# A change to a kernel

A Trainium2 kernel in raw Bass. Each change is traced through the code before it is run; then its result is given, and at the end why.

## The inputs

From the reference program:

~~~python
kernel_name = 'mk_sandwich_d1_jaxref_r4_e963f2'
_drawn_inputs = setup_inputs
def setup_inputs(seed: int=0):
    np.random.seed(seed)
    _w = jnp.asarray
    def _L0_attn_setup():
        import jax, jax.numpy as jnp
        import numpy as np
        NUM_HEADS = 32
        HIDDEN = 512
        HEAD_DIM = HIDDEN // NUM_HEADS
        BATCH = 2
        SEQ = 512
        STD = 0.02
        def _split_heads(x):
            b, s, _ = x.shape
            return x.reshape(b, s, NUM_HEADS, HEAD_DIM).transpose(0, 2, 1, 3)
        key = jax.random.key(seed)
        ks = jax.random.split(key, 9)
        def w(k):
            return jax.random.normal(k, (HIDDEN, HIDDEN), dtype=jnp.float32) * STD
        return {'hidden_states': jax.random.normal(ks[0], (BATCH, SEQ, HIDDEN), dtype=jnp.float32), 'Wq': w(ks[1]), 'bq': jnp.zeros((HIDDEN,), jnp.float32), 'Wk': w(ks[2]), 'bk': jnp.zeros((HIDDEN,), jnp.float32), 'Wv': w(ks[3]), 'bv': jnp.zeros((HIDDEN,), jnp.float32), 'Wo': w(ks[4]), 'bo': jnp.zeros((HIDDEN,), jnp.float32)}
    _L0_attn_in = _L0_attn_setup()
    def _L0_ffn_setup():
        import jax, jax.numpy as jnp
        import numpy as np
        B, S, H, I = (1, 64, 512, 1536)
        def _quantized_matmul(x, w, scale):
            wq = w.astype(jnp.float8_e4m3fn).astype(x.dtype)
            y = jnp.einsum('bsi,io->bso', x, wq)
            return y * scale
        key = jax.random.key(seed)
        ks = jax.random.split(key, 7)
        return {'x': jax.random.normal(ks[0], (B, S, H), dtype=jnp.float32), 'gate_w': jax.random.normal(ks[1], (H, I), dtype=jnp.float32) * 0.02, 'up_w': jax.random.normal(ks[2], (H, I), dtype=jnp.float32) * 0.02, 'down_w': jax.random.normal(ks[3], (I, H), dtype=jnp.float32) * 0.02, 'gate_scale': jax.random.uniform(ks[4], (I,), dtype=jnp.float32, minval=0.5, maxval=1.5), 'up_scale': jax.random.uniform(ks[5], (I,), dtype=jnp.float32, minval=0.5, maxval=1.5), 'down_scale': jax.random.uniform(ks[6], (H,), dtype=jnp.float32, minval=0.5, maxval=1.5)}
    _L0_ffn_in = _L0_ffn_setup()
    _d = {'L0_attn_hidden_states': _L0_attn_in['hidden_states'], 'L0_attn_Wq': _L0_attn_in['Wq'], 'L0_attn_bq': _L0_attn_in['bq'], 'L0_attn_Wk': _L0_attn_in['Wk'], 'L0_attn_bk': _L0_attn_in['bk'], 'L0_attn_Wv': _L0_attn_in['Wv'], 'L0_attn_bv': _L0_attn_in['bv'], 'L0_attn_Wo': _L0_attn_in['Wo'], 'L0_attn_bo': _L0_attn_in['bo'], 'L0_ffn_gate_w': _L0_ffn_in['gate_w'], 'L0_ffn_up_w': _L0_ffn_in['up_w'], 'L0_ffn_down_w': _L0_ffn_in['down_w'], 'L0_ffn_gate_scale': _L0_ffn_in['gate_scale'], 'L0_ffn_up_scale': _L0_ffn_in['up_scale'], 'L0_ffn_down_scale': _L0_ffn_in['down_scale']}
    _x0 = _d['L0_attn_hidden_states']
    _d['L0_attn_hidden_states'] = jax.random.normal(jax.random.fold_in(jax.random.key(seed), 1), (8, 512, 512), dtype=_x0.dtype)
    del _x0
    return _d
def setup_inputs(seed=0):
    import zlib
    import numpy as np
    out = dict(_drawn_inputs(seed))
    spreads = {'L0_attn_bq': (0.0, 0.8),
     'L0_attn_bk': (0.0, 0.8),
     'L0_attn_bv': (0.0, 0.1),
     'L0_attn_bo': (0.0, 0.1)}
    factors = {'L0_attn_Wq': 2.875, 'L0_attn_Wk': 2.825}
    for name, (base, spread) in spreads.items():
        noise = np.random.default_rng([zlib.crc32(name.encode()), seed]).standard_normal(out[name].shape)
        drawn = base * np.exp(spread * noise) if base else spread * noise
        out[name] = jnp.asarray(drawn.astype(out[name].dtype))
    for name, factor in factors.items():
        out[name] = (out[name] * factor).astype(out[name].dtype)
    return out
~~~

## The kernel

This version passes the check below. Parts that the changes do not touch are left out, as marked.

~~~python
# ... lines 1 to 4 stand in the diff
F32R = mybir.dt.float32r
F16 = mybir.dt.float16
BF16 = mybir.dt.bfloat16
I32 = mybir.dt.int32
ALU = mybir.AluOpType
ACT = mybir.ActivationFunctionType
AX = mybir.AxisListType
P = 128
NH = 32
D = 16
GH = 4
# ... lines 16 to 18 left out
LEAD = 7
# ... lines 20 to 22 left out
def aggregate(dve, n, T, width, stats, mean, spread, varpe, stat_done, step_done):
    dve.wait_ge(stat_done, n * T + T)
    dve.tensor_tensor(spread[:, 0, :], stats[:, :, 1], stats[:, :, 4], ALU.add).then_inc(step_done, 1)
    dve.tensor_tensor(spread[:, 1, :], stats[:, :, 1], stats[:, :, 4], ALU.subtract).then_inc(step_done, 1)
    dve.tensor_tensor(spread[:, 2, :], stats[:, :, 2], stats[:, :, 5], ALU.add).then_inc(step_done, 1)
    dve.wait_ge(step_done, n * AGGR + 2)
    dve.tensor_scalar(mean[:], spread[:, 0, :], 0.5, None, ALU.mult).then_inc(step_done, 1)
    dve.tensor_tensor(varpe[:], spread[:, 1, :], spread[:, 1, :], ALU.mult).then_inc(step_done, 1)
    dve.wait_ge(step_done, n * AGGR + 5)
    dve.scalar_tensor_tensor(varpe[:], varpe[:], width / 4.0, spread[:, 2, :], ALU.mult, ALU.add).then_inc(step_done, 1)
    dve.wait_ge(step_done, n * AGGR + 6)
    dve.tensor_scalar(varpe[:], varpe[:], 1.0 / width, EPS, ALU.mult, ALU.add).then_inc(step_done, 1)
def layer(nc, x, Wq, bq, Wk, bk, Wv, bv, Wo, bo, gate_w, up_w, down_w, gate_s, up_s, down_s, out):
    with ExitStack() as ctx:
# ... lines 37 to 66 stand in the diff
    qk_rest = sb("qk_rest", [P, S])
    v_one = sb("v_one", [P, T, NH, 2 * D])
# ... lines 69 to 82 stand in the diff
    cps = ps("contexts", [P, S])
    side = ps("side", [P, S])
    w_in = {n: sem(f"w{n}_in") for n in "qkvo"}
    b_in = sem("biases_in")
    w_split = sem("w_split")
# ... lines 88 to 96 left out
    ln_rstd = {n: sem(f"ln_{n}_rstd") for n in ("in", "out")}
    xn_ready = sem("xn_ready")
    side_full = sem("side_full")
    side_free = sem("side_free")
# ... lines 101 to 103 left out
    rot_free = sem("rot_free")
    qk_h = sem("qk_high_ready")
    qk_m = sem("qk_middle_ready")
    qk_l = sem("qk_low_ready")
# ... lines 108 to 113 left out
    pv_done = sem("contexts_added")
# ... lines 115 to 124 left out
    rows_out = sem("rows_out")
    PROBS0, PV0, ODD0, SHUF0, OUT0 = 2, 2, 1, 1, 16
    def unit(h):
        return [("t", h // GH - 1)] * (h % GH == 0 and h > 0) + [("s", h // GH, h % GH, qc) for qc in range(T)] * (h < NH)
    rot_items = [item for h in range(NH + 1) for item in unit(h)]
    rot_at = {item: i for i, item in enumerate(rot_items)}
    ROT = len(rot_items)
    assert ROT % 2 == 0
    def rot_step(n):
        h = n + LEAD
        if h < NH:
            return [(i, 0) for i in unit(h)]
        return [(("t", G - 1), 0)] * (h == NH) + [(i, 1) for i in unit(h - NH)]
    ahead = [("x", t) for t in range(T)] + [("q", 0), ("k", 0), ("q", 1), ("k", 1), ("v", 0), ("v", 1), ("v", 2)]
# ... lines 139 to 141 left out
    side_items = ahead + [i for n, i in sorted(side_steps.items()) if i not in ahead]
    side_at = {item: i for i, item in enumerate(side_items)}
    SIDE = len(side_items)
    def of_next(item, n):
        return 1 if item in ahead and n >= 14 else 0
    fill_steps = {(4 * g - 11) % STEPS: g for g in range(G)}
    def filled(n, g):
        return (n * (G // SETS) + g // SETS + 1) * FILL
# ... lines 150 to 156 stand in the diff
            dst = probs[:, slot]
            if n == "o":
                v = W.rearrange("(o e j d) n -> j e d o n", o=O, e=2, j=GH)
                for j in range(GH):
                    for e in range(2):
                        lo = 32 * j + D * e
                        sp.dma_start(dst[lo:lo + D, :, :], v[j, e]).then_inc(w_in[n], 16)
# ... lines 164 to 167 left out
        load_weight("q", Wq, 0)
        load_weight("k", Wk, 1)
        load_x(0)
        for i, bias in enumerate((bq, bk)):
            v = bias.rearrange("(o g h d) -> g d h o", o=O, g=2, h=GH)
            for g in range(2):
                for d in range(D):
                    lo = 64 * g + GH * d
                    sp.dma_start(b_qk[lo:lo + GH, i, :], v[g, d], allow_slow_non_contiguous=True).then_inc(b_in, 16)
        sp.dma_start(bv_rows[:], bv.partition_broadcast(P)).then_inc(b_in, 16)
        sp.dma_start(bo_rows[:], bo.partition_broadcast(P)).then_inc(b_in, 16)
        sp.wait_ge(w_split, 1)
        load_weight("v", Wv, 0)
        sp.wait_ge(w_split, 2)
        load_weight("o", Wo, 1)
        def fill(n, g):
            half = slice(64 * (g % 2), 64 * (g % 2) + 64)
            sp.wait_ge(qk_l, (n * O + g // 2) * 2 + 2)
# ... lines 186 to 194 left out
        def send_rows(n, t):
            sp.wait_ge(r_ready, n * T + t + 1)
            sp.dma_start(middle[n, t * P:t * P + P, :], y[:, t, :]).then_inc(rows_out, 16)
        def load_residual(n, t):
            if t >= 2:
                sp.wait_ge(r_ready, n * T + t - 1)
            sp.dma_start(x_res[:, t % 2, :], x[(n + B - 1) % B, t * P:t * P + P, :]).then_inc(res_in[t % 2], 16)
# ... lines 202 to 208 left out
        with sp.Fori(0, B) as b:
            for n in range(STEPS):
                if n % T == 1:
# ... lines 212 to 215 left out
                    sp.wait_ge(st_full, (b * STEPS + max(n - 1, 1)) * 2)
# ... lines 217 to 219 left out
                if n == 6:
                    load_residual(b, 0)
                    load_residual(b, 1)
                if n == 15:
                    load_residual(b, 2)
                    load_residual(b, 3)
                    send_rows(b, 0)
                    send_rows(b, 1)
                if n == 19:
                    send_rows(b, 2)
                    send_rows(b, 3)
                    sp.wait_ge(side_full, (b + 1) * SIDE + side_at[("x", T - 1)] + 1)
# ... lines 232 to 246 stand in the diff
        pool.wait_ge(const_a, 1)
        pool.affine_select(out=ident[:], in_=ident[:], compare_op=ALU.not_equal, fill=1.0, base=0,
                           pattern=[[-1, P]], channel_multiplier=1).then_inc(const_a, 1)
        pool.memset(minus_half[:], -0.5).then_inc(const_a, 1)
        pool.memset(q_st[:], 0.0).then_inc(const_a, 1)
        pool.memset(k_st[:], 0.0).then_inc(const_a, 1)
        pool.memset(v_one[:], 1.0).then_inc(const_a, 1)
        pool.memset(cT_h[:].bitcast(F32), 0.0).then_inc(const_a, 1)
        pool.memset(cT_l[:].bitcast(F32), 0.0).then_inc(const_a, 1)
        pool.memset(ctx_raw[:], 0.0).then_inc(const_a, 1)
        pool.memset(den[:], 1.0).then_inc(const_a, 1)
# ... lines 258 to 260 left out
        def inverse_std(name, n):
            a = norms[name]
            pool.wait_ge(ln_step[name], (n + 1) * AGGR)
            pool.tensor_tensor(a["rstd"][:], a["varpe"][:], minus_half[:], ALU.pow).then_inc(ln_rstd[name], 1)
        def project_low(n, what, o):
            i = (n * O + o) * 2 + "qk".index(what)
            part = 3 * "qk".index(what)
            pool.wait_ge(qk_m, i + 1)
            pool.tensor_tensor(qkT[:, part + 2, :], qk_rest[:], qkT[:, part + 1, :], ALU.subtract).then_inc(qk_l, 1)
        def normalise(k, o, last_use):
# ... lines 271 to 273 left out
            pool.tensor_tensor(cT_h[:, o, :], ctx_raw[:], den[:], ALU.mult).then_inc(c_h, 1)
            pool.wait_ge(c_h, k + 1)
            pool.tensor_tensor(ctx_raw[:], ctx_raw[:], den[:], ALU.mult).then_inc(c_norm, 1)
            pool.wait_ge(c_norm, k + 1)
            pool.tensor_tensor(cT_l[:, o, :], ctx_raw[:], cT_h[:, o, :].bitcast(F32), ALU.subtract).then_inc(c_l, 1)
        def add_residual(n, t):
            pool.wait_ge(yn_ready, n * T + t + 1)
            pool.wait_ge(res_in[t % 2], (n * 2 + t // 2 + 1) * 16)
            pool.tensor_tensor(y[:, t, :], y[:, t, :], x_res[:, t % 2, :], ALU.add).then_inc(r_ready, 1)
        inverse_std("in", 0)
        for item in ahead:
            if item[0] in "qk":
                project_low(0, *item)
        with pool.Fori(0, B) as b:
            for n in range(STEPS):
                if n == 1:
                    normalise(b * O, O - 1, None)
                if n % 8 == 1 and n > 1:
                    o = n // 8 - 1
                    normalise(b * O + 1 + o, o, b * SIDE + side_at[("o", T - 1)] + 1 if o == 0 else None)
# ... lines 294 to 297 left out
                if n == 10:
                    inverse_std("out", b)
                if n in (13, 14):
                    for t in (0, 1) if n == 13 else (2,):
                        add_residual(b, t)
# ... lines 303 to 309 stand in the diff
    def _(act):
        act.sem_inc(p_full, PROBS0)
        act.preload_act_table_set("natural_log_exp_and_others")
        for i, n in enumerate("qkvo"):
            if n == "q":
# ... lines 315 to 317 left out
            for c in range(KC):
                src, dst = probs[:, i % 2, c, :], w_h[n][:, c, :]
                if n in "qk":
                    src = src.rearrange("p (a h d) -> p a d h", h=GH, d=D)
                    dst = dst.rearrange("p (a d h) -> p a d h", h=GH, d=D)
                act.copy(dst, src).then_inc(w_high, 1)
        act.wait_ge(b_in, 16 * (4 * D + 2))
        act.mul(b_qk[:, 0, :], b_qk[:, 0, :], float(D) ** -0.5).then_inc(b_scaled, 1)
        act.wait_ge(b_scaled, 1)
        def side_high(n, item):
# ... lines 328 to 330 left out
            act.wait_ge(side_full, n * SIDE + side_at[item] + 1)
            if what == "x":
                act.copy(xT_h[:, :, i * P:i * P + P], side[:].rearrange("p (c t) -> p c t", c=KC)).then_inc(xTh, 1)
# ... lines 334 to 340 left out
            act.activation(qkT[:, part, :], side[:], ACT.Identity, bias=b_qk[:, part // 3, i:i + 1]).then_inc(qk_h, 1)
        def side_middle(n, item):
            what, i = item
            if what in "qk":
                part = 3 * "qk".index(what)
                act.wait_ge(side_free, n * SIDE + side_at[item] + 1)
                act.copy(qkT[:, part + 1, :], qk_rest[:]).then_inc(qk_m, 1)
        def contexts_even(b, o):
            act.wait_ge(pv_done, PV0 + b * STEPS + (2 * o + 1) * T)
            act.wait_ge(c_l, b * O + o + 1)
            act.mul(ctx_raw[:], cps[:], half_mask[:, 0:1]).then_inc(c0_out, 1)
            act.mul(den[:], cps[:], half_mask[:, 1:2]).then_inc(c0_out, 1)
        def invert(k):
            act.wait_ge(den_sh, SHUF0 + k)
            act.activation(den[:], den[:], ACT.Ln).then_inc(den_ln, 1)
            act.wait_ge(den_ln, k + 1)
            act.activation(den[:], den[:], ACT.Exp, scale=-1.0).then_inc(den_rec, 1)
        act.wait_ge(const_v, 1)
        act.wait_ge(const_a, CONSTS)
        for item in ahead:
            side_high(0, item)
            side_middle(0, item)
        with act.Fori(0, B) as b:
            for n in range(STEPS):
# ... lines 365 to 368 left out
                if n == 1:
                    invert(b * O)
                if n % 8 == 1 and n > 1:
                    invert(b * O + n // 8)
                for u in range(2):
                    act.wait_ge(st_full, (b * STEPS + n) * 2 + u + 1)
                    act.wait_ge(pv_done, PV0 + b * STEPS + n - 1)
                    act.activation(probs[:, n % 2, 2 * u:2 * u + 2, :], work[:, 2 * u:2 * u + 2, :], ACT.Exp).then_inc(p_full, 1)
                if before:
                    side_middle(b + of_next(before, n - 1), before)
# ... lines 379 to 384 stand in the diff
        dve.tensor_reduce(half_mask[:], ident[:].rearrange("p (j e d) -> p e j d", j=GH, e=2), AX.XY, ALU.add).then_inc(const_v, 1)
        dve.sem_inc(c1_out, ODD0)
        dve.sem_inc(den_sh, SHUF0)
        dve.wait_ge(w_in["q"], 16)
        dve.tensor_scalar(probs[:, 0], probs[:, 0], float(D) ** -0.5, None, ALU.mult).then_inc(q_scaled, 1)
        dve.wait_ge(q_scaled, 1)
        for i, n in enumerate("qkvo"):
            for c in range(KC):
                dve.wait_ge(w_high, i * KC + c + 1)
                src, high, dst = probs[:, i % 2, c, :], w_h[n][:, c, :].bitcast(F32), w_l[n][:, c, :]
                if n in "qk":
                    src = src.rearrange("p (a h d) -> p a d h", h=GH, d=D)
                    high, dst = (a.rearrange("p (a d h) -> p a d h", h=GH, d=D) for a in (high, dst))
                last = dve.tensor_tensor(dst, src, high, ALU.subtract)
            last.then_inc(w_split, 1)
        def stats(name, rows, t):
            dve.bn_stats(norms[name]["stats"][:, t, :], rows[:, t, :]).then_inc(ln_stat[name], 1)
        def moments(name, n):
            a = norms[name]
            aggregate(dve, n, T, H, a["stats"], a["mean"], a["spread"], a["varpe"], ln_stat[name], ln_step[name])
        def normalise(name, rows, done, n):
            dve.wait_ge(ln_rstd[name], n + 1)
            for t in range(T):
                dve.tensor_scalar(rows[:, t, :], rows[:, t, :], norms[name]["mean"][:, t:t + 1],
                                  norms[name]["rstd"][:, t:t + 1], ALU.subtract, ALU.mult).then_inc(done, 1)
        def take(n, item, b=None):
            what, i = item
            at = n * SIDE + side_at[item]
            if what == "x":
                dve.wait_ge(xTh, n * T + i + 1)
                toks = slice(i * P, i * P + P)
                dve.tensor_tensor(xT_l[:, :, toks], side[:].rearrange("p (c t) -> p c t", c=KC),
                                  xT_h[:, :, toks].bitcast(F32), ALU.subtract).then_inc(side_free, 1)
            elif what == "v":
                dve.wait_ge(side_full, at + 1)
                if b is not None:
                    dve.wait_ge(pv_done, PV0 + n * STEPS + i - T + 1)
                for e in range(2):
                    dst = v_one[:, i].rearrange("p (a e j) w -> p e a j w", e=2, j=GH)[:, e, :, :, e * D:e * D + D]
                    src, bias = (a.rearrange("p (a e j d) -> p e a j d", e=2, j=GH, d=D)[:, e] for a in (side[:], bv_rows[:]))
                    dve.tensor_tensor(dst, src, bias, ALU.add).then_inc((v_half, side_free)[e], 1)
            elif what == "o":
                take_out(at, n, i)
            else:
# ... lines 429 to 431 left out
                if not (isinstance(k, int) and k == 0):
                    dve.wait_ge(qk_l, k)
                dve.scalar_tensor_tensor(qk_rest[:], side[:], b_qk[:, part // 3, i:i + 1], qkT[:, part, :],
                                         ALU.add, ALU.subtract).then_inc(side_free, 1)
        def take_out(at, n, t):
            dve.wait_ge(side_full, at + 1)
            dve.wait_ge(rows_out, OUT0 + n * T * 16)
            dve.tensor_tensor(y[:, t, :], side[:], bo_rows[:], ALU.add).then_inc(side_free, 1)
        def reduce_maxima(n, item):
# ... lines 441 to 443 left out
            if item[0] == "s":
                _, g, j, qc = item
                dve.tensor_reduce(maxima[:, g % 2, j * T + qc:j * T + qc + 1], bank[:], AX.X, ALU.max).then_inc(rot_free, 1)
# ... lines 447 to 456 left out
            dve.tensor_tensor(max_rest[:], rows, max_part[:, g % 2, 0, :], ALU.subtract).then_inc(rot_free, 1)
            dve.wait_ge(rot_free, at + 1)
            dve.tensor_copy(max_part[:, g % 2, 1, :], max_rest[:]).then_inc(max_step, 1)
            dve.wait_ge(max_step, k * 2 + 2)
            dve.tensor_tensor(max_part[:, g % 2, 2, :], max_rest[:], max_part[:, g % 2, 1, :], ALU.subtract).then_inc(max_ready, 1)
        def contexts_odd(b, o):
            k = b * O + o
            dve.wait_ge(pv_done, PV0 + b * STEPS + (2 * o + 2) * T)
            dve.wait_ge(c0_out, (k + 1) * 2)
            dve.scalar_tensor_tensor(den[:], cps[:], half_mask[:, 0:1], den[:], ALU.mult, ALU.add).then_inc(c1_out, 1)
            dve.wait_ge(c1_out, ODD0 + k * 2 + 1)
            dve.scalar_tensor_tensor(ctx_raw[:], cps[:], half_mask[:, 1:2], ctx_raw[:], ALU.mult, ALU.add).then_inc(c1_out, 1)
            dve.stream_shuffle(den[:], den[:], [(i + D) % 32 for i in range(32)]).then_inc(den_sh, 1)
# ... lines 470 to 478 left out
        for h in range(LEAD):
            for item in unit(h):
                reduce_maxima(0, item)
        with dve.Fori(0, B) as b:
            for n in range(STEPS):
                first, *others = rot_step(n)
                reduce_maxima(b + first[1], first[0])
                if n - 1 in side_steps:
                    item = side_steps[n - 1]
                    take(b + of_next(item, n - 1), item, b)
                    if item[0] == "o":
                        dve.wait_ge(side_free, b * SIDE + side_at[item] + 1)
                        stats("out", y, item[1])
# ... lines 492 to 495 left out
                if n in (1, 2):
                    stats("in", x_rows, 2 * (n - 1))
                    stats("in", x_rows, 2 * (n - 1) + 1)
# ... lines 499 to 502 left out
                if n == 9:
                    moments("out", b)
                if n == 11:
                    normalise("out", y, yn_ready, b)
                if n % 8 == 0 and n:
# ... lines 508 to 518 stand in the diff
        pe.sem_inc(pv_done, PV0)
        pe.sem_inc(rows_out, OUT0)
        pe.wait_ge(const_a, CONSTS)
        pe.wait_ge(w_split, 4)
        def product(out, left, right, first, last):
            for i, (a, c) in enumerate(((0, 0), (1, 0), (0, 1))):
                mm = pe.matmul(out, left[a], right[c], start=first and i == 0, stop=last and i == 2)
            return mm
        def side_piece(at, n, item, c):
            what, i = item
            if c == 0 and not (isinstance(at, int) and at == 0):
                pe.wait_ge(side_free, at)
            toks = slice(i * P, i * P + P)
            if what == "x":
                if c == 0:
                    pe.wait_ge(xn_ready, n * T + i + 1)
                mm = pe.transpose(side[:, c * P:c * P + P], x_rows[:, i, c * P:c * P + P], ident[:])
            elif what in "qk":
                mm = product(side[:], (w_h[what][:, c, toks], w_l[what][:, c, toks]),
                             (xT_h[:, c, :], xT_l[:, c, :]), c == 0, c == KC - 1)
            elif what == "v":
                mm = product(side[:], (xT_h[:, c, toks], xT_l[:, c, toks]),
                             (w_h["v"][:, c, :], w_l["v"][:, c, :]), c == 0, c == KC - 1)
            else:
                if c == 0:
                    pe.wait_ge(c_l, n * O + 1)
                mm = product(side[:], (cT_h[:, c, toks], cT_l[:, c, toks]),
# ... lines 546 to 548 left out
        def rot_item(n, item):
            at = n * ROT + rot_at[item]
            bank = rot[rot_at[item] % 2]
            if not (isinstance(at, int) and at < 2):
                pe.wait_ge(rot_free, at - 1)
            if item[0] == "s":
                _, g, j, qc = item
# ... lines 556 to 559 left out
            else:
                pe.wait_ge(rot_free, at)
                mm = pe.transpose(bank[0:GH * T, 0:P], maxima[:, item[1] % 2, :], ident[:])
            mm.then_inc(rot_full, 1)
        def scores(b, n, u):
            g, c = divmod(n, T)
            pe.wait_ge(p_full, PROBS0 + (b * STEPS + n) * 2 + u - 1)
# ... lines 567 to 572 left out
        def contexts(b, n):
            g, c = divmod(n, T)
            pe.wait_ge(p_full, PROBS0 + (b * STEPS + n + 1) * 2)
            if g == 0:
                pe.wait_ge(side_free, b * SIDE + side_at[("v", c)] + 1)
            if c == 0:
                pe.wait_ge(*((c0_out, (b * O + g // 2 + 1) * 2) if g % 2 else (c1_out, ODD0 + (b * O + g // 2) * 2)))
# ... lines 580 to 582 left out
            mm.then_inc(pv_done, 1)
# ... lines 584 to 589 left out
        with pe.Fori(0, B) as b:
            for n in range(STEPS):
# ... lines 592 to 598 left out
                def piece(c):
                    if side_item:
                        side_piece(later * SIDE + side_at[side_item], later, side_item, c)
# ... lines 602 to 610 left out
                piece(1)
                quarter(4)
                piece(2)
                piece(3)
            contexts(b, STEPS - 1)
# ... lines 616 to 647 stand in the diff
    xT_h = sb("xT_high_ffn", [P, KC, S], F16)
    xT_l = sb("xT_low_ffn", [P, KC, S], F16)
    gate = sb("gate", [P, 2, S])
    fuse = sb("fuse", [P, 2, S])
    fuse_h = sb("fuse_high", [P, 2, S], F32R)
    fuse_l = sb("fuse_low", [P, 2, S], F32R)
    norms = {n: {k: sb(f"{k}_{n}_ffn", s) for k, s in (("stats", [P, T, 6]), ("mean", [P, T]), ("spread", [P, 3, T]),
# ... lines 655 to 670 stand in the diff
    ln_step = {n: sem(f"ln_{n}_step_ffn") for n in ("in", "out")}
    ln_rstd = {n: sem(f"ln_{n}_rstd_ffn") for n in ("in", "out")}
    xn_ready = sem("xn_ready_ffn")
    xT_full = sem("xT_in_ring")
    xTh = sem("xT_high_ready_ffn")
# ... lines 676 to 679 left out
    fh = sem("fuse_high_ready")
    fl = sem("fuse_low_ready")
    down_done = sem("down_added")
    y_ready = sem("y_ready_ffn")
# ... lines 684 to 716 stand in the diff
        def end_rows(n):
            sp.dma_start(x_res[:], middle[n + 1].rearrange("(t p) h -> p t h", p=P)).then_inc(res_in, 16)
# ... lines 719 to 729 stand in the diff
        end_rows(B - 1)
        sp.wait_ge(rows_out, B * T * 16)
# ... lines 732 to 772 stand in the diff
                act.mul(xT_h[:, c, :], ring[:, c // 2, c % 2, :], XS).then_inc(xTh, 1)
        def batch(b, first):
            for f in range(F):
# ... lines 776 to 782 stand in the diff
                if not first or f >= 2:
                    act.wait_ge(down_done, k - 1)
# ... lines 785 to 792 stand in the diff
        with act.Fori(1, B) as b:
# ... lines 794 to 818 stand in the diff
                    dve.wait_ge(*y_at[t])
                dve.bn_stats(norms[name]["stats"][:, t, :], rows[:, t, :]).then_inc(ln_stat[name], 1)
        def moments(name, n):
            a = norms[name]
            aggregate(dve, n, T, H, a["stats"], a["mean"], a["spread"], a["varpe"], ln_stat[name], ln_step[name])
        def normalise(name, rows, done, n):
            dve.wait_ge(ln_rstd[name], n + 1)
            for t in range(T):
                dve.tensor_scalar(rows[:, t, :], rows[:, t, :], norms[name]["mean"][:, t:t + 1],
                                  norms[name]["rstd"][:, t:t + 1], ALU.subtract, ALU.mult).then_inc(done, 1)
        def add_residual(n):
            dve.wait_ge(res_in, (n + 1) * 16)
            for t in range(T):
                dve.wait_ge(yn_ready, n * T + t + 1)
                dve.tensor_tensor(y[:, t, :], y[:, t, :], x_res[:, t, :], ALU.add).then_inc(r_ready, 1)
        def x_low(n):
            for c in range(KC):
                dve.wait_ge(xTh, n * KC + c + 1)
                dve.scalar_tensor_tensor(xT_l[:, c, :], ring[:, c // 2, c % 2, :], XS, xT_h[:, c, :],
                                         ALU.mult, ALU.subtract).then_inc(xTl, 1)
        y_at = [None] * T
        def batch(b, first):
            for f in range(F):
# ... lines 842 to 848 stand in the diff
                    normalise("out", y, yn_ready, b - 1)
                    add_residual(b - 1)
                if f == 3:
                    dve.wait_ge(x_in, (b + 2) * 16)
                    stats("in", x_rows)
# ... lines 854 to 861 left out
                dve.scalar_tensor_tensor(fuse[:, f % 2, :], ring[:, f % 2, 1, :], us[:, f:f + 1], gate[:, f % 2, :],
                                         ALU.mult, ALU.mult).then_inc(fused, 1)
            x_low(b + 1)
            dve.wait_ge(down_done, (b + 1) * F)
            if not first:
                dve.wait_ge(rows_out, b * T * 16)
            for t in range(T):
                dve.tensor_tensor(y[:, t, :], acc[:, t, :], ds_rows[:], ALU.mult).then_inc(y_ready, 1)
                y_at[t] = (y_ready, b * T + t + 1)
            stats("out", y)
# ... lines 872 to 882 stand in the diff
        with dve.Fori(1, B) as b:
            batch(b, False)
        moments("out", B - 1)
        normalise("out", y, yn_ready, B - 1)
        add_residual(B - 1)
    @block.tensor
    def _(pe):
        def transposes(n, half, first):
            if half == 0:
                pe.wait_ge(xn_ready, (n + 1) * T)
            if not first:
                pe.wait_ge(fused, n * F - 1 + half)
            for c in (2 * half, 2 * half + 1):
                for t in range(T):
                    mm = pe.transpose(ring[:, half, c % 2, t * P:t * P + P], x_rows[:, t, c * P:c * P + P], ident[:])
                mm.then_inc(xT_full, 1)
# ... lines 899 to 905 stand in the diff
                pe.wait_ge(fused, k - 1)
            for w, weight in enumerate((gate_q, up_q)):
                for c in range(KC):
                    for i, part in enumerate((xT_h, xT_l)):
                        mm = pe.matmul(ring[:, f % 2, w, :], weight[:, c, f * P:f * P + P], part[:, c, :],
                                       start=(c == 0 and i == 0), stop=(c == KC - 1 and i == 1))
# ... lines 912 to 918 stand in the diff
            for t in range(T):
                toks = slice(t * P, t * P + P)
                for i, part in enumerate((fuse_h, fuse_l)):
                    mm = pe.matmul(acc[:, t, :], part[:, f % 2, toks], down_q[:, f, :],
                                   start=(f == 0 and i == 0), stop=(f == F - 1 and i == 1))
            mm.then_inc(down_done, 1)
        def batch(b, first):
            for f in range(F):
                gate_up(b, f, first)
                if 0 < f < F - 1:
                    down(b, f - 1, first)
            transposes(b + 1, 0, False)
            down(b, F - 2, first)
            transposes(b + 1, 1, False)
            down(b, F - 1, first)
# ... lines 934 to 938 left out
_INS = ['L0_attn_hidden_states', 'L0_attn_Wq', 'L0_attn_bq', 'L0_attn_Wk', 'L0_attn_bk', 'L0_attn_Wv', 'L0_attn_bv',
        'L0_attn_Wo', 'L0_attn_bo', 'L0_ffn_gate_w', 'L0_ffn_up_w', 'L0_ffn_down_w', 'L0_ffn_gate_scale',
        'L0_ffn_up_scale', 'L0_ffn_down_scale']
def kernel(**inputs):
    import numpy as np
    import concourse.bacc as bacc
    from concourse.bass_utils import run_bass_kernel_spmd
    nc = bacc.Bacc("TRN2", target_bir_lowering=False, num_devices=1)
    arrays, args = {}, []
    for name in _INS:
        a = np.ascontiguousarray(inputs[name])
        arrays[f"in_{name}"] = a
        args.append(nc.dram_tensor(f"in_{name}", a.shape, mybir.dt.from_np(a.dtype), kind="ExternalInput").ap())
    shape = inputs[_INS[0]].shape
# ... lines 953 to 956 left out
~~~

## The check

Each version is built for the chip and then run in the instruction-level simulator with its race detector on. The run must end, and the outputs must be finite and agree with the reference within bounds. A version can fail by a data race, a semaphore race, a deadlock, NaN or inf, wrong values, a read of memory that it has not written, or a refusal by the build. The simulator fills memory that was never written with NaN and refuses most reads of bytes that still belong to an earlier tile.

## Change 1, to the kernel above

~~~diff
--- before.py
+++ after.py
@@ -1,4 +1,5 @@
 from contextlib import ExitStack
+from types import SimpleNamespace
 import concourse.bass as bass
 from concourse import mybir
 F32 = mybir.dt.float32
@@ -37,30 +38,101 @@
         B, S, H = x.shape
         middle = nc.dram_tensor("middle_rows", [B + 1, S, H], F32, kind="Internal").ap()
         ident = ctx.enter_context(nc.sbuf_tensor("ident", [P, P], F32))
-        with ExitStack() as inner:
-            attention_pass(nc, inner, ident, x, Wq, bq, Wk, bk, Wv, bv, Wo, bo, middle)
-        with ExitStack() as inner:
-            ffn_pass(nc, inner, ident, middle, gate_w, up_w, down_w, gate_s, up_s, down_s, out)
-def attention_pass(nc, ctx, ident, x, Wq, bq, Wk, bk, Wv, bv, Wo, bo, middle):
+        with nc.Block() as block:
+            shared = attention_pass(nc, ctx, block, ident, x, Wq, bq, Wk, bk, Wv, bv, Wo, bo,
+                                    (gate_w, up_w, down_w), middle)
+            ffn_pass(nc, ctx, block, shared, ident, middle, gate_s, up_s, down_s, out)
+def weight_rounding(nc, ctx, gate_w, up_w, down_w):
+    H, I = gate_w.shape
+    KC = H // P
+    F = I // P
+    QF = H // P
+    RAW = 8
+    sb = lambda name, shape, dt=F32: ctx.enter_context(nc.sbuf_tensor(name, shape, dt))
+    sem = lambda name: ctx.enter_context(nc.semaphore(name))
+    gate_q = sb("gate_q", [P, KC, I], F16)
+    up_q = sb("up_q", [P, KC, I], F16)
+    down_q = sb("down_q", [P, F, H], F32R)
+    w_raw = sb("w_raw", [P, RAW, H])
+    w_magic = sb("w_magic", [P, 2, H])
+    w_sum = sb("w_sum", [P, 2, H])
+    w_round = sb("w_rounded", [P, 2, H])
+    w_big = sb("w_overflow", [P, 2, H])
+    raw_in = [sem(f"w_raw_in{i}") for i in range(RAW)]
+    power = sem("w_power_ready")
+    magic = sem("w_magic_ready")
+    summed = sem("w_summed")
+    rounded = sem("w_rounded_ready")
+    big = sem("w_overflow_ready")
+    quant = sem("w_quantised")
+    jobs, gate_up_jobs, down_job = [], {}, {}
+    for q in range(F // QF):
+        cols = slice(q * H, q * H + H)
+        for c in range(KC):
+            jobs.append((gate_w[c * P:c * P + P, cols], gate_q[:, c, cols]))
+            jobs.append((up_w[c * P:c * P + P, cols], up_q[:, c, cols]))
+        gate_up_jobs[q] = len(jobs)
+        for f in range(q * QF, q * QF + QF):
+            jobs.append((down_w[f * P:f * P + P, :], down_q[:, f, :]))
+            down_job[f] = len(jobs)
+    def load(sp, i):
+        if i >= RAW:
+            sp.wait_ge(summed, i - RAW + 1)
+        sp.dma_start(w_raw[:, i % RAW, :], jobs[i][0]).then_inc(raw_in[i % RAW], 16)
+    def add_magic(dve, i):
+        dve.wait_ge(raw_in[i % RAW], (i // RAW + 1) * 16)
+        if i >= 2:
+            dve.wait_ge(rounded, i - 1)
+        w, m = w_raw[:, i % RAW, :], w_magic[:, i % 2, :]
+        dve.tensor_scalar(m.bitcast(I32), w.bitcast(I32), 0x7F800000, None, ALU.bitwise_and).then_inc(power, 1)
+        dve.wait_ge(power, i + 1)
+        dve.tensor_scalar(m, m, 2.0 ** -6, 1.5 * 2.0 ** 20, ALU.max, ALU.mult).then_inc(magic, 1)
+        dve.wait_ge(magic, i + 1)
+        dve.tensor_tensor(w_sum[:, i % 2, :], w, m, ALU.add).then_inc(summed, 1)
+    def take_magic(pool, i):
+        pool.wait_ge(summed, i + 1)
+        if i >= 2:
+            pool.wait_ge(quant, i - 1)
+        pool.tensor_tensor(w_round[:, i % 2, :], w_sum[:, i % 2, :], w_magic[:, i % 2, :], ALU.subtract).then_inc(rounded, 1)
+    def overflow(act, i):
+        act.wait_ge(rounded, i + 1)
+        if i >= 2:
+            act.wait_ge(quant, i - 1)
+        act.mul(w_big[:, i % 2, :], w_round[:, i % 2, :], 1.1 * 2.0 ** 119).then_inc(big, 1)
+    def store(dve, i):
+        dve.wait_ge(big, i + 1)
+        dve.scalar_tensor_tensor(jobs[i][1], w_big[:, i % 2, :], 0.0, w_round[:, i % 2, :], ALU.mult, ALU.add).then_inc(quant, 1)
+    def quantise(dve, i):
+        add_magic(dve, i)
+        if i >= 1:
+            store(dve, i - 1)
+        if i == len(jobs) - 1:
+            store(dve, i)
+    return SimpleNamespace(F=F, QF=QF, count=len(jobs), gate_up_jobs=gate_up_jobs, down_job=down_job, quant=quant,
+                           gate_q=gate_q, up_q=up_q, down_q=down_q, load=load, quantise=quantise,
+                           take_magic=take_magic, overflow=overflow)
+def attention_pass(nc, ctx, block, ident, x, Wq, bq, Wk, bk, Wv, bv, Wo, bo, ffn_weights, middle):
     B, S, H = x.shape
     T = S // P
     KC = H // P
     G = NH // GH
     O = G // 2
     STEPS = G * T
-    sb = lambda name, shape, dt=F32: ctx.enter_context(nc.sbuf_tensor(name, shape, dt))
-    ps = lambda name, shape: ctx.enter_context(nc.psum_tensor(name, shape, F32))
+    turns = ExitStack()
+    sb = lambda name, shape, dt=F32: turns.enter_context(nc.sbuf_tensor(name, shape, dt))
+    keep = lambda name, shape, dt=F32: ctx.enter_context(nc.sbuf_tensor(name, shape, dt, side="right"))
+    ps = lambda name, shape: turns.enter_context(nc.psum_tensor(name, shape, F32))
     sem = lambda name: ctx.enter_context(nc.semaphore(name))
-    w_h = {n: sb(f"w{n}_high", [P, KC, H], F32R) for n in "qkvo"}
-    w_l = {n: sb(f"w{n}_low", [P, KC, H], F32R) for n in "qkvo"}
-    b_qk = sb("bias_qk", [P, 2, O])
+    w_h = {n: (keep if n == "o" else sb)(f"w{n}_high", [P, KC, H], F32R) for n in "qkvo"}
+    w_l = {n: (keep if n == "o" else sb)(f"w{n}_low", [P, KC, H], F32R) for n in "qkvo"}
+    b_qk = keep("bias_qk", [P, 2, O])
     bv_rows = sb("bias_v_rows", [P, H])
-    bo_rows = sb("bias_o_rows", [P, H])
-    half_mask = sb("half_mask", [P, 2])
-    minus_half = sb("minus_half", [P, T])
+    bo_rows = keep("bias_o_rows", [P, H])
+    half_mask = keep("half_mask", [P, 2])
+    minus_half = keep("minus_half", [P, T])
     x_rows = sb("x_rows", [P, T, H])
-    x_res = sb("x_residual", [P, 2, H])
-    y = sb("y", [P, T, H])
+    x_res = keep("x_residual", [P, 2, H])
+    y = keep("y", [P, T, H])
     xT_h = sb("xT_high", [P, KC, S], F32R)
     xT_l = sb("xT_low", [P, KC, S], F32R)
     qkT = sb("qkT", [P, 6, S], BF16)
@@ -69,14 +141,14 @@
     q_st = sb("q_stack", [P, SETS * GH, S], BF16)
     k_st = sb("k_stack", [P, SETS * GH, S], BF16)
     probs = sb("probs", [P, 2, GH, S])
-    cT_h = sb("ctxT_high", [P, O, S], F32R)
-    cT_l = sb("ctxT_low", [P, O, S], F32R)
-    ctx_raw = sb("ctx_raw", [P, S])
-    den = sb("denominators", [P, S])
+    cT_h = keep("ctxT_high", [P, O, S], F32R)
+    cT_l = keep("ctxT_low", [P, O, S], F32R)
+    ctx_raw = keep("ctx_raw", [P, S])
+    den = keep("denominators", [P, S])
     maxima = sb("maxima", [P, 2, GH * T])
     max_part = sb("max_parts", [GH * T, 2, 3, P], BF16)
     max_rest = sb("max_rest", [GH * T, P])
-    norms = {n: {k: sb(f"{k}_{n}", s) for k, s in (("stats", [P, T, 6]), ("mean", [P, T]), ("spread", [P, 3, T]),
+    norms = {n: {k: keep(f"{k}_{n}", s) for k, s in (("stats", [P, T, 6]), ("mean", [P, T]), ("spread", [P, 3, T]),
                                                    ("varpe", [P, T]), ("rstd", [P, T]))} for n in ("in", "out")}
     rot = [ps(f"maxima_scores{i}", [P, S]) for i in range(2)]
     work = ps("scores", [P, 4, S])
@@ -150,7 +222,12 @@
     def slots(g):
         s = g % SETS
         return slice(s * GH, s * GH + GH)
-    block = ctx.enter_context(nc.Block())
+    turns.close()
+    rounding = weight_rounding(nc, ctx, *ffn_weights)
+    BEFORE = 3
+    BESIDE = BEFORE + T + 1
+    shared = SimpleNamespace(rounding=rounding, rounded=BESIDE, minus_half=minus_half, side_free=side_free,
+                             side_items=B * SIDE + len(ahead) + T, rows_out=rows_out, rows_before_last=OUT0 + B * T * 16)
     @block.sync
     def _(sp):
         def load_weight(n, W, slot):
@@ -232,15 +309,23 @@
                     load_x(b + 2)
         load_residual(B, 0)
         load_residual(B, 1)
-        load_residual(B, 2)
-        load_residual(B, 3)
-        for t in range(T):
-            send_rows(B, t)
-        sp.wait_ge(rows_out, OUT0 + (B + 1) * T * 16)
+        sp.wait_ge(side_free, B * SIDE + len(ahead))
+        sp.wait_ge(qk_l, (B * O + 2) * 2)
+        sp.wait_ge(pv_done, PV0 + B * STEPS)
+        sp.wait_ge(rot_free, B * ROT + sum(len(unit(h)) for h in range(LEAD)))
         sp.wait_ge(x_in, (B + 2) * 16)
         for g in range(SETS - 1):
             sp.wait_ge(stack_in[g], filled(B, g))
         sp.wait_ge(m_in[0], (B * (G // 2) + 1) * 48)
+        for i in range(BESIDE):
+            rounding.load(sp, i)
+        def last_rows():
+            for t in range(T):
+                if t < T - 2:
+                    load_residual(B, t + 2)
+                send_rows(B, t)
+            sp.wait_ge(rows_out, OUT0 + (B + 1) * T * 16)
+        shared.last_rows = last_rows
     @block.gpsimd
     def _(pool):
         pool.memset(ident[:], 0.0).then_inc(const_a, 1)
@@ -303,7 +388,10 @@
                 if n == 16:
                     add_residual(b, 3)
         normalise(B * O, O - 1, None)
+        for i in range(BESIDE - 1):
+            rounding.take_magic(pool, i)
         inverse_std("out", B)
+        rounding.take_magic(pool, BESIDE - 1)
         for t in range(T):
             add_residual(B, t)
     @block.scalar
@@ -379,6 +467,8 @@
                 if n % 8 == 4:
                     contexts_even(b, n // 8)
         invert(B * O)
+        for i in range(BESIDE):
+            rounding.overflow(act, i)
     @block.vector
     def _(dve):
         dve.wait_ge(const_a, 2)
@@ -508,11 +598,15 @@
                     contexts_odd(b, n // 8 - 1)
             take(b + 1, ("v", 2), b)
             contexts_odd(b, O - 1)
+        for i in range(BEFORE):
+            rounding.quantise(dve, i)
         for t in range(T):
             take_out(B * SIDE + len(ahead) + t, B, t)
             dve.wait_ge(side_free, B * SIDE + len(ahead) + t + 1)
             stats("out", y, t)
+            rounding.quantise(dve, BEFORE + t)
         moments("out", B)
+        rounding.quantise(dve, BESIDE - 1)
         normalise("out", y, yn_ready, B)
     @block.tensor
     def _(pe):
@@ -616,32 +710,24 @@
         for t in range(T):
             for c in range(KC):
                 side_piece(B * SIDE + len(ahead) + t, B, ("o", t), c)
-def ffn_pass(nc, ctx, ident, middle, gate_w, up_w, down_w, gate_s, up_s, down_s, out):
+    return shared
+def ffn_pass(nc, ctx, block, shared, ident, middle, gate_s, up_s, down_s, out):
     B, S, H = out.shape
-    I = gate_w.shape[1]
     T = S // P
     KC = H // P
-    F = I // P
+    rounding = shared.rounding
+    gate_q, up_q, down_q = rounding.gate_q, rounding.up_q, rounding.down_q
+    F = rounding.F
     XS = 1024.0
-    QF = H // P
+    QF = rounding.QF
     sb = lambda name, shape, dt=F32: ctx.enter_context(nc.sbuf_tensor(name, shape, dt))
     ps = lambda name, shape: ctx.enter_context(nc.psum_tensor(name, shape, F32))
     sem = lambda name: ctx.enter_context(nc.semaphore(name))
-    gate_q = sb("gate_q", [P, KC, I], F16)
-    up_q = sb("up_q", [P, KC, I], F16)
-    down_q = sb("down_q", [P, F, H], F32R)
     gs_in = sb("gate_scale_in", [P, F])
     us_in = sb("up_scale_in", [P, F])
     gs = sb("gate_scale", [P, F])
     us = sb("up_scale", [P, F])
     ds_rows = sb("down_scale_rows", [P, H])
-    minus_half = sb("minus_half_ffn", [P, T])
-    RAW = 8
-    w_raw = sb("w_raw", [P, RAW, H])
-    w_magic = sb("w_magic", [P, 2, H])
-    w_sum = sb("w_sum", [P, 2, H])
-    w_round = sb("w_rounded", [P, 2, H])
-    w_big = sb("w_overflow", [P, 2, H])
     x_rows = sb("x_rows_ffn", [P, T, H])
     x_res = sb("x_residual_ffn", [P, T, H])
     y = sb("y_ffn", [P, T, H])
@@ -655,16 +741,8 @@
                                                        ("varpe", [P, T]), ("rstd", [P, T]))} for n in ("in", "out")}
     ring = ps("ring", [P, 2, 2, S])
     acc = ps("down_sums", [P, T, H])
-    raw_in = [sem(f"w_raw_in{i}") for i in range(RAW)]
     s_in = sem("scales_in")
     s_ready = sem("scales_ready")
-    const_p = sem("constants_ffn")
-    power = sem("w_power_ready")
-    magic = sem("w_magic_ready")
-    summed = sem("w_summed")
-    rounded = sem("w_rounded_ready")
-    big = sem("w_overflow_ready")
-    quant = sem("w_quantised")
     x_in = sem("x_in_ffn")
     res_in = sem("x_residual_in_ffn")
     ln_stat = {n: sem(f"ln_{n}_stat_ffn") for n in ("in", "out")}
@@ -684,33 +762,18 @@
     yn_ready = sem("y_normalised_ffn")
     r_ready = sem("row_sum_ready_ffn")
     rows_out = sem("rows_out_ffn")
-    jobs, gate_up_jobs, down_job = [], {}, {}
-    for q in range(F // QF):
-        cols = slice(q * H, q * H + H)
-        for c in range(KC):
-            jobs.append((gate_w[c * P:c * P + P, cols], gate_q[:, c, cols]))
-            jobs.append((up_w[c * P:c * P + P, cols], up_q[:, c, cols]))
-        gate_up_jobs[q] = len(jobs)
-        for f in range(q * QF, q * QF + QF):
-            jobs.append((down_w[f * P:f * P + P, :], down_q[:, f, :]))
-            down_job[f] = len(jobs)
-    START = gate_up_jobs[0] + 2
+    START = rounding.gate_up_jobs[0] + 2
     def jobs_at(f):
         lo = START + f * 3
-        return range(min(lo, len(jobs)), min(lo + 3, len(jobs)))
-    assert jobs_at(F - 1).stop == len(jobs) and jobs_at(QF - 1).stop >= gate_up_jobs[1] + 2
-    block = ctx.enter_context(nc.Block())
+        return range(min(lo, rounding.count), min(lo + 3, rounding.count))
+    assert jobs_at(F - 1).stop == rounding.count and jobs_at(QF - 1).stop >= rounding.gate_up_jobs[1] + 2
     @block.sync
     def _(sp):
-        for i, (src, _) in enumerate(jobs[:RAW]):
-            sp.dma_start(w_raw[:, i, :], src).then_inc(raw_in[i], 16)
+        sp.wait_ge(shared.rows_out, shared.rows_before_last)
         sp.dma_start(x_rows[:], middle[1].rearrange("(t p) h -> p t h", p=P)).then_inc(x_in, 16)
         sp.dma_start(gs_in[:], gate_s.rearrange("(f p) -> p f", p=P), allow_slow_non_contiguous=True).then_inc(s_in, 16)
         sp.dma_start(us_in[:], up_s.rearrange("(f p) -> p f", p=P), allow_slow_non_contiguous=True).then_inc(s_in, 16)
         sp.dma_start(ds_rows[:], down_s.partition_broadcast(P)).then_inc(s_in, 16)
-        def load_raw(i):
-            sp.wait_ge(summed, i - RAW + 1)
-            sp.dma_start(w_raw[:, i % RAW, :], jobs[i][0]).then_inc(raw_in[i % RAW], 16)
         def load_x(n):
             sp.wait_ge(xT_full, (n + 1) * KC)
             sp.dma_start(x_rows[:], middle[(n + 1) % B + 1].rearrange("(t p) h -> p t h", p=P)).then_inc(x_in, 16)
@@ -719,11 +782,12 @@
             for t in range(T):
                 sp.wait_ge(r_ready, n * T + t + 1)
                 sp.dma_start(out[n, t * P:t * P + P, :], y[:, t, :]).then_inc(rows_out, 16)
-        for i in range(RAW, START):
-            load_raw(i)
+        for i in range(shared.rounded, START):
+            rounding.load(sp, i)
+        shared.last_rows()
         load_x(0)
-        for i in range(START, len(jobs)):
-            load_raw(i)
+        for i in range(START, rounding.count):
+            rounding.load(sp, i)
         with sp.Fori(1, B) as b:
             load_x(b)
             end_rows(b - 1)
@@ -732,41 +796,29 @@
         sp.wait_ge(x_in, (B + 1) * 16)
     @block.gpsimd
     def _(pool):
-        pool.memset(minus_half[:], -0.5).then_inc(const_p, 1)
-        pool.wait_ge(const_p, 1)
         def inverse_std(name, n):
             pool.wait_ge(ln_step[name], (n + 1) * AGGR)
-            pool.tensor_tensor(norms[name]["rstd"][:], norms[name]["varpe"][:], minus_half[:], ALU.pow).then_inc(ln_rstd[name], 1)
-        def take_magic(i):
-            pool.wait_ge(summed, i + 1)
-            if i >= 2:
-                pool.wait_ge(quant, i - 1)
-            pool.tensor_tensor(w_round[:, i % 2, :], w_sum[:, i % 2, :], w_magic[:, i % 2, :], ALU.subtract).then_inc(rounded, 1)
+            pool.tensor_tensor(norms[name]["rstd"][:], norms[name]["varpe"][:], shared.minus_half[:], ALU.pow).then_inc(ln_rstd[name], 1)
         def batch(b, first):
             for f in range(F):
                 if first:
                     for i in jobs_at(f):
-                        take_magic(i)
+                        rounding.take_magic(pool, i)
                 elif f == 1:
                     inverse_std("out", b - 1)
                 if f == 5:
                     inverse_std("in", b + 1)
                 pool.wait_ge(fh, b * F + f + 1)
                 pool.tensor_tensor(fuse_l[:, f % 2, :], fuse[:, f % 2, :], fuse_h[:, f % 2, :].bitcast(F32), ALU.subtract).then_inc(fl, 1)
-        for i in range(START):
-            take_magic(i)
         inverse_std("in", 0)
+        for i in range(shared.rounded, START):
+            rounding.take_magic(pool, i)
         batch(0, True)
         with pool.Fori(1, B) as b:
             batch(b, False)
         inverse_std("out", B - 1)
     @block.scalar
     def _(act):
-        def overflow(i):
-            act.wait_ge(rounded, i + 1)
-            if i >= 2:
-                act.wait_ge(quant, i - 1)
-            act.mul(w_big[:, i % 2, :], w_round[:, i % 2, :], 1.1 * 2.0 ** 119).then_inc(big, 1)
         def x_high(n):
             for c in range(KC):
                 act.wait_ge(xT_full, n * KC + c + 1)
@@ -776,7 +828,7 @@
                 k = b * F + f
                 if first:
                     for i in jobs_at(f):
-                        overflow(i)
+                        rounding.overflow(act, i)
                 act.wait_ge(gu_full, k * 2 + 1)
                 act.activation(gate[:, f % 2, :], ring[:, f % 2, 0, :], ACT.Silu, scale=gs[:, f:f + 1]).then_inc(silu, 1)
                 act.wait_ge(fused, k + 1)
@@ -785,8 +837,8 @@
                 act.copy(fuse_h[:, f % 2, :], fuse[:, f % 2, :]).then_inc(fh, 1)
             x_high(b + 1)
         act.preload_act_table(ACT.Silu)
-        for i in range(START):
-            overflow(i)
+        for i in range(shared.rounded, START):
+            rounding.overflow(act, i)
         act.wait_ge(s_ready, 2)
         x_high(0)
         batch(0, True)
@@ -794,25 +846,6 @@
             batch(b, False)
     @block.vector
     def _(dve):
-        def add_magic(i):
-            dve.wait_ge(raw_in[i % RAW], (i // RAW + 1) * 16)
-            if i >= 2:
-                dve.wait_ge(rounded, i - 1)
-            w, m = w_raw[:, i % RAW, :], w_magic[:, i % 2, :]
-            dve.tensor_scalar(m.bitcast(I32), w.bitcast(I32), 0x7F800000, None, ALU.bitwise_and).then_inc(power, 1)
-            dve.wait_ge(power, i + 1)
-            dve.tensor_scalar(m, m, 2.0 ** -6, 1.5 * 2.0 ** 20, ALU.max, ALU.mult).then_inc(magic, 1)
-            dve.wait_ge(magic, i + 1)
-            dve.tensor_tensor(w_sum[:, i % 2, :], w, m, ALU.add).then_inc(summed, 1)
-        def store(i):
-            dve.wait_ge(big, i + 1)
-            dve.scalar_tensor_tensor(jobs[i][1], w_big[:, i % 2, :], 0.0, w_round[:, i % 2, :], ALU.mult, ALU.add).then_inc(quant, 1)
-        def quantise(i):
-            add_magic(i)
-            if i >= 1:
-                store(i - 1)
-            if i == len(jobs) - 1:
-                store(i)
         def stats(name, rows):
             for t in range(T):
                 if name == "out":
@@ -842,7 +875,7 @@
                 k = b * F + f
                 if first:
                     for i in jobs_at(f):
-                        quantise(i)
+                        rounding.quantise(dve, i)
                 elif f == 0:
                     moments("out", b - 1)
                 elif f == 2:
@@ -872,11 +905,11 @@
         dve.wait_ge(s_in, 48)
         dve.tensor_scalar(gs[:], gs_in[:], 1.0 / XS, None, ALU.mult).then_inc(s_ready, 1)
         dve.tensor_scalar(us[:], us_in[:], 1.0 / XS, None, ALU.mult).then_inc(s_ready, 1)
-        for i in range(START):
-            quantise(i)
         dve.wait_ge(x_in, 16)
         stats("in", x_rows)
         moments("in", 0)
+        for i in range(shared.rounded, START):
+            rounding.quantise(dve, i)
         normalise("in", x_rows, xn_ready, 0)
         x_low(0)
         batch(0, True)
@@ -899,7 +932,7 @@
         def gate_up(b, f, first):
             k = b * F + f
             if first and f % QF == 0:
-                pe.wait_ge(quant, gate_up_jobs[f // QF])
+                pe.wait_ge(rounding.quant, rounding.gate_up_jobs[f // QF])
             if f == 0:
                 pe.wait_ge(xTl, (b + 1) * KC)
             elif f >= 2:
@@ -912,7 +945,9 @@
                 mm.then_inc(gu_full, 1)
         def down(b, f, first):
             if first:
-                pe.wait_ge(quant, down_job[f])
+                pe.wait_ge(rounding.quant, rounding.down_job[f])
+                if f == 0:
+                    pe.wait_ge(shared.side_free, shared.side_items)
             elif f == 0:
                 pe.wait_ge(y_ready, b * T)
             pe.wait_ge(fl, b * F + f + 1)
~~~

### Trace

1. Hunks in order.
 - The two passes now share one `nc.Block()`; the boundary between two blocks is gone.
 - `weight_rounding` is new and carries the former FFN buffers, semaphores and jobs.
 - In attention, `sb`/`ps` go to `turns`, closed before any instruction is emitted. `keep` puts w_o, b_qk, bo_rows, half_mask, minus_half, x_res, y, cT, ctx_raw, den and norms on the right side.
 - SP gets new waits, `rounding.load` 0..7 and `last_rows`. Pool, ACT and DVE get jobs 0..7.
 - The FFN loses its job code and own `minus_half`, and gains waits on `rows_out` and `side_free`.

2. Space. Left attention buffers after `ident`, in KiB: w_h and w_l for q,k,v 0–48, bv_rows 48–50, x_rows 50–58, xT 58–74, qkT 74–80, qk_rest 80–82, v_one 82–98, then stacks, probs and maxima. New tenants: gate_q 0–12, up_q 12–24, down_q 24–48, w_raw 48–64, w_magic, w_sum, w_round and w_big 64–80, then scales, ds_rows, x_rows, x_res, y, xT and the gate/fuse buffers to about 131. The right side holds about 51. That makes about 182 against roughly 208 usable (the Trainium skill's SBUF page). Attention's own total is unchanged in substance. Overlap is only with buffers in `turns`, so the question is ordering.

3. Are PE reads of the q/k/v weights, xT and x_rows over before w_raw and gate_q are written? SP waits `side_free >= B*SIDE + len(ahead)`. Each side item adds one to it (x, q, k, o once; v through `(v_half, side_free)[e]`, e=1). There are 11 ahead items at first plus SIDE per batch, so the threshold is reached exactly by the last `take(b + 1, ("v", 2), b)`, which follows PE's final v product. The e=0 v_one write is earlier on DVE, a strict FIFO, as the code's `last.then_inc(w_split, 1)` also uses. Ordered.

4. qkT and qk_rest: `qk_l >= (B*O + 2)*2`. Each batch gives 8, and the next batch's q0,k0,q1,k1 give 4, so this is the last `project_low`, which itself follows ACT's middle copy. The stacks are written by SP's DMAs; with the steps `(4*g - 11) % 32` = 21, 25, 29 for g=0..2, three groups are prefetched, and `stack_in` is waited for all `SETS - 1` sets, with `m_in[0]` for the maxima. PE's prefetched score reads end in `rot_free >= B*ROT + sum(len(unit(h)) for h<LEAD)`: steps 25..31 of `rot_step` take units 0..6, exactly LEAD units. The count matches.

5. v_one and probs: `pv_done >= PV0 + B*STEPS` comes from `contexts(b, STEPS - 1)`, PE's last read of both; the scores stand ahead of it in PE order. The last x load lands under `x_in >= (B+2)*16`. So every DMA into the reused area follows the old accesses. Do the compute writers inherit it? DVE waits `raw_in`, pool waits `summed`, ACT waits `rounded`: a chain from the SP loads. The FFN's x_rows and scale DMAs stand later on SP. Closed.

6. Is anything still used after job 0 left in the freed area? The tail uses `take_out` (side, bo_rows, y), `normalise` and `invert` (ctx_raw, den, cT), PE's o product (w_o, cT), and `stats`/`moments` (norms). All are `keep` or PSUM. `inverse_std` in the FFN reads `shared.minus_half`, kept and already written by pool in attention's setup. Nothing reads a moved name.

7. PSUM: rot 2, work 4, contexts 1, side 1 become ring (rot0, rot1, work0, work1) and acc (work2, work3, contexts, side). Ring's first write waits `xn_ready` from DVE, later than DVE's rot reads; ACT's reads of work ended before PE's last `p_full` wait. For acc, `down` with f=0 waits `side_free >= B*SIDE + len(ahead) + T`, the fourth `take_out`. DVE's `contexts_odd` read precedes that in FIFO, and it waited on ACT's `c0_out`. No bank is met by two engines.

8. Deadlock, start. DVE finishes `contexts_odd` before job 0, so ACT's `invert` and pool's last `normalise` can proceed; both stand before their first job. quantise(0) needs raw_in[0]=16, and every SP threshold from steps 3 to 5 is already produced without DVE's new code. quantise(1) stores 0 with big=1 from overflow(0), from take_magic(0), from summed=1. quantise(2) needs rounded 1 and big 2. Then `take_out(0)` needs PE, which needs `c_l`, from pool's earlier `normalise`, and rows_out 16+B*T*16, sends already issued.

9. Deadlock, middle and end. BESIDE=8. quantise(6) stores 5 (big 6). Pool's take_magic(6) needs summed 7 and quant 5, both given by then. `moments("out", B)` follows on DVE, so pool's `inverse_std` after take_magic(6) is met. quantise(7) stores 6 with big 7, without needing take_magic(7). `normalise` then gets its rstd; take_magic(7) gets summed 8 before the residual adds. No cycle.

10. Does SP block pool's residual adds? After the FFN's first DMAs, SP runs load(8) and load(9), needing summed 1 and 2, then `last_rows`. t=0 issues residual 2 after r_ready B*T+1; t=1 issues residual 3 after B*T+2. Pool's adds for t=0,1 use the residuals loaded before the jobs. So adds 2 and 3 are fed in time, and x_res is not overwritten early.

11. FFN prologue: DVE needs s_in 48 and x_in 16, issued by SP before `last_rows`; moments feeds pool's `inverse_std("in", 0)` after its adds. quantise(8): rounded 7, raw_in[0]=32, big 8. quantise(9): rounded 8, big 9 from ACT's overflow(8) after pool's take_magic(8). SP then waits xT_full at `load_x(0)`, which needs quant for no transpose. Job 10 loads after it. Job total 36, START 10, remaining counts to 36. Closed.

12. DRAM: the first read is `middle[1]`; `rows_before_last` = OUT0+B*T*16 means all rows 0..B-1 have landed. `middle[B]` is read by later loads, after `last_rows` waits for OUT0+(B+1)*T*16.

13. Legality: the job operands are unchanged and no PSUM goes to pool. Two bodies per engine in one block, and `last_rows` used in the second, depend on the builder keeping definition order; nothing printed speaks against it. Semaphores of both passes now coexist, but far below 256, the core's count, of which some are reserved. The riskiest new access is w_raw and gate_q over attention's left buffers, closed by SP's wait list before `rounding.load(sp, i)`. The forecast is a pass, with remaining doubt about the shared block.

Verdict before the run: it passes the check (chance of passing: 83 in 100).

### Result

The version passed the check.

## Why change 1 passed

A near version deadlocked:

~~~text
DeadlockException: Deadlock detected!
simulate(): machine quiescent with 5 timeline(s) still parked — deadlock:
  Core 0: PL waits for DVE, DVE waits for SP, SP waits for PL.
  The program has branches, so an instruction said to be still to come may never run.
  Core 0: PL is stuck at I-694 (EventSemaphore, just before kernel.py:96): w_summed (Sem162) is 4 and must be >= 5. DVE I-2539 (TensorTensor, kernel.py:91) would add 1, but comes 3 instructions after I-2534, where DVE is stuck; 31 more instructions would add to it.
[cut]
~~~

From that version to this one:

~~~diff
--- before.py
+++ after.py
@@ -227,4 +227,6 @@
     BEFORE = 3
     BESIDE = BEFORE + T + 1
+    shared = SimpleNamespace(rounding=rounding, rounded=BESIDE, minus_half=minus_half, side_free=side_free,
+                             side_items=B * SIDE + len(ahead) + T, rows_out=rows_out, rows_before_last=OUT0 + B * T * 16)
     @block.sync
     def _(sp):
@@ -318,9 +320,11 @@
         for i in range(BESIDE):
             rounding.load(sp, i)
-            if i == BEFORE:
-                load_residual(B, 2)
-                load_residual(B, 3)
-        for t in range(T):
-            send_rows(B, t)
+        def last_rows():
+            for t in range(T):
+                if t < T - 2:
+                    load_residual(B, t + 2)
+                send_rows(B, t)
+            sp.wait_ge(rows_out, OUT0 + (B + 1) * T * 16)
+        shared.last_rows = last_rows
     @block.gpsimd
     def _(pool):
@@ -707,6 +711,5 @@
             for c in range(KC):
                 side_piece(B * SIDE + len(ahead) + t, B, ("o", t), c)
-    return SimpleNamespace(rounding=rounding, rounded=BESIDE, minus_half=minus_half, side_free=side_free,
-                           side_items=B * SIDE + len(ahead) + T, rows_out=rows_out, rows_start=OUT0)
+    return shared
 def ffn_pass(nc, ctx, block, shared, ident, middle, gate_s, up_s, down_s, out):
     B, S, H = out.shape
@@ -767,5 +770,5 @@
     @block.sync
     def _(sp):
-        sp.wait_ge(shared.rows_out, shared.rows_start + (B + 1) * T * 16)
+        sp.wait_ge(shared.rows_out, shared.rows_before_last)
         sp.dma_start(x_rows[:], middle[1].rearrange("(t p) h -> p t h", p=P)).then_inc(x_in, 16)
         sp.dma_start(gs_in[:], gate_s.rearrange("(f p) -> p f", p=P), allow_slow_non_contiguous=True).then_inc(s_in, 16)
@@ -782,4 +785,5 @@
         for i in range(shared.rounded, START):
             rounding.load(sp, i)
+        shared.last_rows()
         load_x(0)
         for i in range(START, rounding.count):
~~~

The easiest break was SP's queue order. SP must feed `w_raw` for the eight jobs, while its residual loads wait on Pool, whose residual adds stand after `rounding.take_magic(pool, BESIDE - 1)`. Here `for i in range(BESIDE): rounding.load(sp, i)` issues loads 0 to 7 with no `r_ready` wait among them. Residuals 2 and 3 move into `last_rows`.

The near version had `if i == BEFORE: load_residual(B, 2)` inside that loop, after load 3. That call waits `r_ready >= B*T + 1`, which Pool gives only after all eight `take_magic`. The message shows Pool at `w_summed` 4, needing 5, which is `take_magic` of job 4. DVE waits for SP, likely on `raw_in[4]`, because load 4 was never issued. SP waits for Pool, likely on `r_ready`; that part of the message is cut.

Moving the sends later also needs the FFN's first wait relaxed to `rows_before_last`, `OUT0 + B*T*16`. The old threshold, with `(B + 1) * T * 16`, would now stand ahead of the sends that meet it (not run). `middle[1]` is already covered by the smaller count.

The rule comes from the code and the message: an in-order queue must not wait on a result that needs its own later instruction.

On a chip. No chip run of this version is shown, and a pass in the simulator leaves that open.

The trace in hindsight. Steps 8 to 11 decided it; step 10 traces the SP order that the near version broke, though step 8 checks only `raw_in[0]` and no step spells out loads 4 to 7. The recount agrees: BESIDE 8, START 10, 36 jobs, threshold `B*SIDE + 11`, 8 PSUM banks.

Step 4's "three groups are prefetched" follows from `fill_steps`, but its match with `SETS - 1`, and the DMAs of `fill`, rest on left-out lines. Step 13's "far below 256" was not counted, and its two bodies per engine in one block rested on a guess; the pass settles, for build and simulator, that the semaphores fit and that the shared block works. It does not settle "far": the message numbers `w_summed` Sem162, with the FFN's own semaphores created after it.

To carry over. When DMAs of a later phase are moved into an earlier phase's in-order queue, check each wait between them for a result that depends on a DMA still behind that wait.
